# Router/LoRA-A logits stage of the AdaLN-FFN kernel: fold matrix, PE matmuls and PSUM layout, with the surrounding two-level Winograd pipeline

A Trainium2 kernel in Tile, reviewed for correctness before it was run.

## The reference

~~~python
import numpy as np
import jax
import jax.numpy as jnp
def _softmax(x, axis=-1):
    return jax.nn.softmax(x, axis=axis)
def _gelu(x):
    return jax.nn.gelu(x, approximate=True)
def _silu(x):
    return jax.nn.silu(x)
def _sigmoid(x):
    return jax.nn.sigmoid(x)
def _layernorm(x, axis=-1, eps=1e-05):
    m = jnp.mean(x, axis=axis, keepdims=True)
    v = jnp.var(x, axis=axis, keepdims=True)
    return (x - m) / jnp.sqrt(v + eps)
def _scatter_add(tgt, idx, src, axis=0):
    return tgt.at[idx].add(src)
def _segment_sum(src, seg, n):
    return jax.ops.segment_sum(src, seg, n)
kernel_name = 'mk_adaln_ffn_d1_seqx_r2_033c92'
def setup_inputs(seed: int=0):
    np.random.seed(seed)
    _w = jnp.asarray
    def _rec_inputs():
        import jax
        import jax.numpy as jnp
        _rk = jax.random.key(seed)
        x = -0.000125 + 0.9999 * jax.random.normal(jax.random.fold_in(_rk, 1), (32, 128, 2048), jnp.float32)
        _lenS = 128 - jax.random.randint(jax.random.fold_in(_rk, 7), (32,), 0, max(1, 128 // 4) + 1, jnp.int32)
        _lenS2 = 128 - jax.random.randint(jax.random.fold_in(_rk, 8), (32,), 0, max(1, 128 // 4) + 1, jnp.int32)
        condB_codebook = -0.0625 + 0.715345 * jax.random.normal(jax.random.fold_in(_rk, 11), (32,), jnp.float32)
        return (x, condB_codebook)
    x, condB_codebook = _rec_inputs()
    def _L0_cond_setup():
        import jax, jax.numpy as jnp
        import numpy as np
        GROUP = 128
        LORA_ALPHA = 32.0
        LORA_RANK = 64
        key = jax.random.key(seed)
        k1, k2, k3, k4 = jax.random.split(key, 4)
        O, I = (2048, 2048)
        x = jax.random.normal(k1, (4, 1024, I), dtype=jnp.float32)
        weight = jax.random.normal(k2, (O, I), dtype=jnp.float32) * 0.02
        wg = weight.reshape(O, I // GROUP, GROUP)
        scale_log = jnp.log(jnp.clip(jnp.max(jnp.abs(wg), axis=2, keepdims=True), 1e-05))
        codebook = jnp.array([-1.0, -0.25, 0.0, 1.0], dtype=jnp.float32)
        lora_A = jax.random.normal(k3, (LORA_RANK, I), dtype=jnp.float32) * 0.02
        lora_B = jax.random.normal(k4, (O, LORA_RANK), dtype=jnp.float32) * 0.02
        return {'x': x, 'weight': weight, 'scale_log': scale_log, 'codebook': codebook, 'lora_A': lora_A, 'lora_B': lora_B}
    _L0_cond_all = _L0_cond_setup()
    _L0_cond_in = {k: v for k, v in _L0_cond_all.items() if k in ('weight', 'scale_log', 'lora_A', 'lora_B')}
    del _L0_cond_all
    def _L0_ffn_setup():
        import jax, jax.numpy as jnp
        import numpy as np
        B, S, D, O, R, E = (4, 1024, 2048, 2048, 16, 8)
        SCALING = 32.0 / 16.0
        key = jax.random.key(seed)
        ks = jax.random.split(key, 7)
        x = jax.random.normal(ks[0], (B, S, D), dtype=jnp.float32)
        W_base = jax.random.normal(ks[1], (O, D), dtype=jnp.float32) * 0.02
        b_base = jnp.zeros((O,), dtype=jnp.float32)
        A_w = jax.random.normal(ks[2], (R, D), dtype=jnp.float32) * 0.02
        B_w = jax.random.normal(ks[3], (O, R), dtype=jnp.float32) * 0.02
        router_w = jax.random.normal(ks[4], (E, D), dtype=jnp.float32) * 0.02
        cores = jax.random.normal(ks[5], (E, R, R), dtype=jnp.float32)
        return {'x': x, 'W_base': W_base, 'b_base': b_base, 'A_w': A_w, 'B_w': B_w, 'router_w': router_w, 'cores': cores}
    _L0_ffn_all = _L0_ffn_setup()
    _L0_ffn_in = {k: v for k, v in _L0_ffn_all.items() if k in ('W_base', 'b_base', 'A_w', 'B_w', 'router_w', 'cores')}
    del _L0_ffn_all
    return {'x': x, 'condB_codebook': condB_codebook, 'L0_cond_weight': _L0_cond_in['weight'], 'L0_cond_scale_log': _L0_cond_in['scale_log'], 'L0_cond_lora_A': _L0_cond_in['lora_A'], 'L0_cond_lora_B': _L0_cond_in['lora_B'], 'L0_ffn_W_base': _L0_ffn_in['W_base'], 'L0_ffn_b_base': _L0_ffn_in['b_base'], 'L0_ffn_A_w': _L0_ffn_in['A_w'], 'L0_ffn_B_w': _L0_ffn_in['B_w'], 'L0_ffn_router_w': _L0_ffn_in['router_w'], 'L0_ffn_cores': _L0_ffn_in['cores']}
def reference(x, condB_codebook, L0_cond_weight, L0_cond_scale_log, L0_cond_lora_A, L0_cond_lora_B, L0_ffn_W_base, L0_ffn_b_base, L0_ffn_A_w, L0_ffn_B_w, L0_ffn_router_w, L0_ffn_cores):
    import jax
    import jax.numpy as jnp
    def _L0_cond_ref(x, weight, scale_log, codebook, lora_A, lora_B):
        import jax, jax.numpy as jnp
        import numpy as np
        GROUP = 128
        LORA_ALPHA = 32.0
        LORA_RANK = 64
        O, I = weight.shape
        lora_delta = lora_B @ lora_A * (LORA_ALPHA / LORA_RANK)
        cb = codebook / jnp.clip(jnp.max(jnp.abs(codebook)), 1e-08)
        scale = jnp.exp(scale_log)
        wg = (weight + lora_delta).reshape(O, I // GROUP, GROUP)
        normalized = wg / scale
        thresholds = (cb[:-1] + cb[1:]) * 0.5
        idx = jnp.searchsorted(thresholds, normalized, side='left')
        quantized = cb[idx]
        w = jax.lax.stop_gradient(quantized - normalized) + normalized
        w_q = (w * scale).reshape(O, I)
        w_eff = w_q + lora_delta
        return x @ w_eff.T
    def _L0_ffn_ref(x, W_base, b_base, A_w, B_w, router_w, cores):
        import jax, jax.numpy as jnp
        import numpy as np
        B, S, D, O, R, E = (4, 1024, 2048, 2048, 16, 8)
        SCALING = 32.0 / 16.0
        result = jnp.einsum('bsd,od->bso', x, W_base) + b_base
        ax = jnp.einsum('bsd,rd->bsr', x, A_w)
        probs = jax.nn.softmax(jnp.einsum('bsd,ed->bse', x, router_w), axis=-1)
        per_expert = jnp.einsum('bsr,erq->bseq', ax, cores)
        mixed = jnp.einsum('bseq,bse->bsq', per_expert, probs)
        result = result + jnp.einsum('bsr,or->bso', mixed, B_w) * SCALING
        return result
    x = x + _L0_ffn_ref(_L0_cond_ref(x, L0_cond_weight, L0_cond_scale_log, condB_codebook, L0_cond_lora_A, L0_cond_lora_B), L0_ffn_W_base, L0_ffn_b_base, L0_ffn_A_w, L0_ffn_B_w, L0_ffn_router_w, L0_ffn_cores)
    return x
_drawn_inputs = setup_inputs
def setup_inputs(seed=0):
    import zlib
    import numpy as np
    out = dict(_drawn_inputs(seed))
    spreads = {'L0_ffn_b_base': (0.0, 0.1)}
    factors = {}
    for name, (base, spread) in spreads.items():
        noise = np.random.default_rng([zlib.crc32(name.encode()), seed]).standard_normal(out[name].shape)
        drawn = base * np.exp(spread * noise) if base else spread * noise
        out[name] = jnp.asarray(drawn.astype(out[name].dtype))
    for name, factor in factors.items():
        out[name] = (out[name] * factor).astype(out[name].dtype)
    return out
~~~

## The kernel before

This version failed with a data race:

~~~text
PsumBankConflict: PSUM bank conflict (core 0): PE WRITE(ra_0_4648) and the earlier PE WRITE(ra_0_4648) both use PSUM bank 7, partitions 0-31, and nothing orders them: the earlier instruction is PE instruction #1940 and engine PE is only synchronized with PE instructions through #1904. PSUM collision: two Tensor Engine matmuls from different row tiles (stationary operands at SBUF partitions 0 and 64, tiling mode 64x128) write the same PSUM bank quadrant (partitions 0-127 and 0-127) without ordering. The PE array runs different row tiles of one tiling mode concurrently; on trn2 this is NRT error 1004 (PSUM_COLLISION) at 4 or more fp32 columns per matmul and silently wrong sums at 1-2 columns. Order the two with a semaphore wait, or put them on different banks. (neuron-cc's scheduler fences such pairs, in a pass concourse does not run; Tile serializes the accesses to each PSUM bank.)
Prior Instruction I-4652 :  PE Matmult out=[dt.float32@ra_0_4648_set+96:[[256, 128], [1, 32]]] in=[dt.float32@stack_4292_set:[[32, 64], [1, 32]], dt.float32@accs_0_4626_set+384:[[512, 64], [1, 128]]] start_tensor_calc=False stop_tensor_calc=False tile_size=(64, 128) tile_position=(0, 0) 
Current Instruction I-4653 :  PE Matmult out=[dt.float32@ra_0_4648_set+128:[[256, 128], [1, 32]]] in=[dt.float32@stack_4292_set+2048:[[32, 64], [1, 32]], dt.float32@accs_0_4626_set+32768:[[512, 64], [1, 128]]] start_tensor_calc=False stop_tensor_calc=False tile_size=(64, 128) tile_position=(64, 0) 
~~~

~~~python
from contextlib import ExitStack
import concourse.bass as bass
import concourse.tile as tile
from concourse import mybir
from concourse.bass import ts
from concourse.masks import make_identity
from concourse._compat import with_exitstack
F32 = mybir.dt.float32
BF16 = mybir.dt.bfloat16
U16 = mybir.dt.uint16
I32 = mybir.dt.int32
AF = mybir.ActivationFunctionType
ALU = mybir.AluOpType
AX = mybir.AxisListType
PSUM = bass.MemoryType.PSUM
DRAM = bass.MemoryType.DRAM
P = 128
BIG = 3.0e38
LORA_SCALE = 32.0 / 64.0
MIX_SCALE = 32.0 / 16.0
def quantizer_tables(nc, work, const, psum, cb):
    K = cb.shape[1]
    T = K - 1
    levels = K.bit_length() - 1
    assert K == 1 << levels
    top = work.tile([P, 1], F32, name="top")
    nc.vector.tensor_reduce(top, cb, AX.X, ALU.max, apply_absolute_value=True)
    nc.vector.tensor_scalar(top, top, 1e-8, None, ALU.max)
    rtop = work.tile([P, 1], F32, name="rtop")
    nc.vector.reciprocal(rtop, top)
    nc.vector.tensor_scalar(cb, cb, rtop, None, ALU.mult)
    t = work.tile([P, T], F32, name="t")
    nc.vector.tensor_tensor(t, cb[:, 0:T], cb[:, 1:K], ALU.add)
    nc.vector.tensor_scalar(t, t, 0.5, None, ALU.mult)
    lo = work.tile([P, 1], F32, name="lo0")
    hi = work.tile([P, 1], F32, name="hi0")
    nc.vector.memset(lo, -BIG)
    nc.vector.memset(hi, BIG)
    for d in range(levels):
        n = 1 << d
        first, apart = (K >> (d + 1)) - 1, K >> d
        node = t[:, first : first + (n - 1) * apart + 1 : apart]
        lo2 = work.tile([P, n, 2], F32, name=f"lo{d + 1}")
        hi2 = work.tile([P, n, 2], F32, name=f"hi{d + 1}")
        nc.vector.tensor_copy(lo2[:, :, 0], lo)
        nc.vector.tensor_tensor(lo2[:, :, 1], lo, node, ALU.max)
        nc.vector.tensor_tensor(hi2[:, :, 0], hi, node, ALU.min)
        nc.vector.tensor_copy(hi2[:, :, 1], hi)
        lo, hi = (a.rearrange("p n c -> p (n c)") for a in (lo2, hi2))
    before = work.tile([P, T, T], F32, name="before")
    nc.gpsimd.memset(before, 0.0)
    for m in range(1, T):
        nc.gpsimd.memset(before[:, m, 0:m], 1.0)
    place = work.tile([P, T], F32, name="place")
    nc.vector.tensor_reduce(place, before, AX.X, ALU.add)
    def inner(a, n):
        return a.unsqueeze(1).to_broadcast([P, n, a.shape[1]])
    def outer(a, n):
        return a.unsqueeze(2).to_broadcast([P, a.shape[1], n])
    less = work.tile([P, T, T], F32, name="less")
    nc.vector.tensor_tensor(less, inner(t, T), outer(t, T), ALU.is_equal)
    nc.vector.tensor_tensor(before, before, less, ALU.mult)
    nc.vector.tensor_tensor(less, inner(t, T), outer(t, T), ALU.is_lt)
    nc.vector.tensor_tensor(less, less, before, ALU.add)
    rank = work.tile([P, T], F32, name="rank")
    nc.vector.tensor_reduce(rank, less, AX.X, ALU.add)
    nc.vector.tensor_tensor(less, inner(rank, T), outer(place, T), ALU.is_equal)
    nc.vector.tensor_tensor(less, less, inner(t, T), ALU.mult)
    tsort = work.tile([P, T], F32, name="tsort")
    nc.vector.tensor_reduce(tsort, less, AX.X, ALU.add)
    leaf = work.tile([P, T, K], F32, name="leaf")
    below = work.tile([P, T, K], F32, name="below")
    nc.vector.tensor_tensor(leaf, outer(tsort, K), inner(lo, T), ALU.is_ge)
    nc.vector.tensor_tensor(below, outer(tsort, K), inner(hi, T), ALU.is_lt)
    nc.vector.tensor_tensor(leaf, leaf, below, ALU.mult)
    nc.vector.tensor_tensor(leaf, leaf, inner(cb, T), ALU.mult)
    step = psum.tile([P, T], F32, name="step")
    nc.vector.tensor_reduce(step, leaf, AX.X, ALU.add)
    neg_t = const.tile([P, T], F32, name="neg_t")
    nc.vector.tensor_scalar(neg_t, tsort, -1.0, 0.0, ALU.mult, ALU.add)
    return neg_t, step
def exp_exact(nc, work, out, x):
    shape = list(x.shape)
    v = nc.vector
    v.tensor_scalar(x, x, -87.0, 88.0, ALU.max, ALU.min)
    k = work.tile(shape, F32, name="exp_k")
    half = 1.5 * 2.0**23
    v.tensor_scalar(k, x, 1.44269504088896341, half, ALU.mult, ALU.add)
    v.tensor_scalar(k, k, half, None, ALU.subtract)
    r = work.tile(shape, F32, name="exp_r")
    v.scalar_tensor_tensor(r, k, -0.693359375, x, ALU.mult, ALU.add)
    v.scalar_tensor_tensor(r, k, 2.12194440e-4, r, ALU.mult, ALU.add)
    y = work.tile(shape, F32, name="exp_y")
    v.tensor_scalar(y, r, 1.9875691500e-4, None, ALU.mult)
    for c in (1.3981999507e-3, 8.3334519073e-3, 4.1665795894e-2, 1.6666665459e-1, 5.0000001201e-1):
        v.scalar_tensor_tensor(y, y, c, r, ALU.add, ALU.mult)
    v.tensor_tensor(y, y, r, ALU.mult)
    v.tensor_tensor(y, y, r, ALU.add)
    bits = work.tile(shape, I32, name="exp_bits")
    v.tensor_scalar(bits, k, 127.0, float(1 << 23), ALU.add, ALU.mult)
    v.scalar_tensor_tensor(out, y, 1.0, bits.bitcast(F32), ALU.add, ALU.mult)
@with_exitstack
def adaln_ffn_kernel(
    ctx: ExitStack,
    tc: tile.TileContext,
    xT: bass.AP,
    codebook: bass.AP,
    weight: bass.AP,
    scale_log: bass.AP,
    lora_A: bass.AP,
    lora_B: bass.AP,
    lora_BT: bass.AP,
    wbT: bass.AP,
    bias: bass.AP,
    raT: bass.AP,
    bwT: bass.AP,
    cores: bass.AP,
    outT: bass.AP,
):
    nc = tc.nc
    D, N = xT.shape
    NS, _, NM, _ = weight.shape
    NQ = wbT.shape[0]
    OQ = wbT.shape[3]
    O = NQ * OQ
    NOB = O // P
    NI = D // P
    R = lora_A.shape[0]
    NRA = raT.shape[2]
    Q = bwT.shape[0]
    E = NRA - Q
    K = codebook.shape[0]
    T = K - 1
    F = NM * P
    RP = 32
    TG = 1024
    HT = TG // 2
    QT = TG // 4
    NG = N // TG
    NSUB = TG // P
    const = ctx.enter_context(tc.tile_pool(name="const", bufs=1))
    dram = ctx.enter_context(tc.tile_pool(name="dram", bufs=1, space=DRAM))
    rac = const.tile([P, NS, RP], F32, name="rac")
    nc.gpsimd.memset(rac, 0.0)
    wc_dram = [dram.tile([P, NS, OQ], F32, name=f"wc_dram{oq}") for oq in range(NQ)]
    with ExitStack() as sa:
        sa.enter_context(tc.manual_schedule())
        big = sa.enter_context(tc.tile_pool(name="big", bufs=NQ))
        psum_t = sa.enter_context(tc.tile_pool(name="psum_t", bufs=1, space=PSUM))
        psum_d = sa.enter_context(tc.tile_pool(name="psum_d", bufs=1, space=PSUM))
        psum_m = sa.enter_context(tc.tile_pool(name="psum_m", bufs=3, space=PSUM))
        ca = sa.enter_context(tc.tile_pool(name="ca", bufs=1))
        scale = ca.tile([P, NS, NM], F32, name="scale")
        rscale = ca.tile([P, NS, NM], F32, name="rscale")
        wpool = sa.enter_context(tc.tile_pool(name="wpool", bufs=2))
        lora_BT_sb = ca.tile([R, NM, P], F32, name="lora_BT_sb")
        strips = {}
        def load(s):
            w = wpool.tile([P, NM, P], F32, tag="w", name=f"w_{s}")
            nc.sync.dma_start(w, weight[s])
            la = wpool.tile([R, P], F32, tag="la", name=f"la_{s}", bufs=3)
            nc.sync.dma_start(la, lora_A[:, ts(s, P)])
            strips[s] = {"w": w, "la": la}
        with tc.tile_pool(name="tables", bufs=1) as tables:
            log = tables.tile([P, NS * NM], F32, name="log")
            nc.scalar.dma_start(log, scale_log.rearrange("p s m -> p (s m)"))
            nc.scalar.dma_start(lora_BT_sb, lora_BT.rearrange("r (m p) -> r m p", p=P))
            cb = const.tile([P, K], F32, name="cb")
            nc.sync.dma_start(cb, codebook.partition_broadcast(P))
            load(0)
            load(1)
            exp_exact(nc, tables, scale.rearrange("p s m -> p (s m)"), log)
            nc.vector.reciprocal(rscale, scale)
            neg_t, step = quantizer_tables(nc, tables, const, psum_t, cb)
        apool = sa.enter_context(tc.tile_pool(name="apool", bufs=3))
        mpool = sa.enter_context(tc.tile_pool(name="mpool", bufs=2))
        spool = sa.enter_context(tc.tile_pool(name="spool", bufs=2))
        lora_B_sb = ca.tile([P, NM, R], F32, name="lora_B_sb")
        nc.sync.dma_start(lora_B_sb, lora_B.rearrange("(m p) r -> p m r", p=P))
        ra_sb = ca.tile([P, NM, NRA], F32, name="ra_sb")
        nc.sync.dma_start(ra_sb, raT)
        wb = []
        for oq in range(NQ):
            b = big.tile([P, NM, OQ], F32, tag="big", name=f"wb_{oq}")
            for h in range(2):
                m = ts(h, NM // 2)
                (nc.sync if h == 0 else nc.scalar).dma_start(b[:, m, :], wbT[oq][:, m, :])
            wb.append(b)
        def delta(s):
            d = psum_d.tile([P, NM, P], F32, tag="d", name=f"d_{s}")
            for m in range(NM):
                nc.tensor.matmul(
                    d[:, m, :], lora_BT_sb[:, m, :], strips[s]["la"], start=True, stop=True
                )
            strips[s]["d"] = d
        def normalize(s):
            w = strips[s]["w"]
            a = apool.tile([P, NM, P], F32, tag="a", name=f"a_{s}")
            nc.gpsimd.tensor_copy(a.rearrange("p m i -> p (m i)"), cb[:, 0:1].to_broadcast([P, F]))
            strips[s]["a"] = a
            nc.vector.scalar_tensor_tensor(
                w, strips[s]["d"], LORA_SCALE, w, ALU.mult, ALU.add
            )
            nc.gpsimd.tensor_tensor(
                w, w, rscale[:, s, :].unsqueeze(2).to_broadcast([P, NM, P]), ALU.mult
            )
        def quantize(s, at):
            q = strips[s]["w"].rearrange("p m i -> p (m i)")
            a = strips[s]["a"].rearrange("p m i -> p (m i)")
            for r in range(T):
                above = mpool.tile([P, F], BF16, tag="above", name=f"above_{s}_{r}")
                nc.scalar.activation(above, q, AF.Relu, bias=neg_t[:, r : r + 1])
                nc.vector.copy_predicated(
                    a, above.bitcast(U16), step[:, r : r + 1].to_broadcast([P, F])
                )
                for do in at.get(r, []):
                    do()
        def straight_through(s):
            w, a = strips[s]["w"], strips[s]["a"]
            nc.gpsimd.tensor_tensor(a, a, w, ALU.subtract)
            nc.gpsimd.tensor_tensor(a, a, w, ALU.add)
            nc.gpsimd.tensor_tensor(
                a, a, scale[:, s, :].unsqueeze(2).to_broadcast([P, NM, P]), ALU.mult
            )
        lora_c = ca.tile([R, O + NRA], F32, name="lora_c")
        def columns(oq):
            return slice(oq * OQ, (oq + 1) * OQ) if oq < NQ else slice(O, O + NRA)
        def rhs(oq, m):
            return wb[oq][:, m, :] if oq < NQ else ra_sb[:, m, :]
        def lora_columns(oq):
            c = columns(oq)
            n = c.stop - c.start
            ps = psum_m.tile([P, OQ], F32, tag="m", name=f"lc_{oq}")
            for m in range(NM):
                nc.tensor.matmul(
                    ps[:R, :n], lora_B_sb[:, m, :], rhs(oq, m), start=(m == 0), stop=(m == NM - 1)
                )
            nc.scalar.mul(lora_c[:, c], ps[:R, :n], LORA_SCALE)
        def multiply(s, oq):
            c = columns(oq)
            n = c.stop - c.start
            ps = psum_m.tile([P, OQ], F32, tag="m", name=f"m_{s}_{oq}")
            for m in range(NM):
                nc.tensor.matmul(
                    ps[:, :n], strips[s]["a"][:, m, :], rhs(oq, m), start=(m == 0), stop=False
                )
            nc.tensor.matmul(ps[:, :n], strips[s]["la"], lora_c[:, c], start=False, stop=True)
            strips[s][oq] = ps
        def keep(s, oq):
            ps = strips[s][oq]
            if oq == NQ:
                nc.scalar.copy(rac[:, s, 0:NRA], ps[:, :NRA])
                return
            out = spool.tile([P, OQ], F32, tag="out", name=f"out_{s}_{oq}")
            nc.scalar.copy(out, ps)
            nc.sync.dma_start(wc_dram[oq][:, s, :], out)
        order = [NQ] + list(range(NQ))
        delta(0)
        normalize(0)
        for s in range(NS):
            at = {}
            def behind(r, f, *args):
                at.setdefault(r, []).append(lambda: f(*args))
            if s + 1 < NS:
                if s > 0:
                    load(s + 1)
                delta(s + 1)
                behind(14, normalize, s + 1)
            if s > 0:
                for k, oq in enumerate(order):
                    behind(6 * k, multiply, s - 1, oq)
                    if k < NQ:
                        behind(min(6 * k + 13, T - 1), keep, s - 1, oq)
                if s > 1:
                    behind(6, keep, s - 2, order[NQ])
            elif s == 0:
                for k in range(NQ + 1):
                    behind(26 + k, lora_columns, k)
            quantize(s, at)
            straight_through(s)
        keep(NS - 2, order[NQ])
        for oq in order:
            multiply(NS - 1, oq)
            keep(NS - 1, oq)
    OUTER = [1, 5, 6, 2, 3, 7, 4]
    INNER = [1, 6, 2, 5, 7, 3, 4]
    slot = {m: i for i, m in enumerate(OUTER)}
    SPARE = len(OUTER)
    NK = NS // 4
    HB = NK * 2
    s_dram = dram.tile([7, 7, P, NK, OQ], F32, name="s_dram")
    with ExitStack() as sc:
        sc.enter_context(tc.manual_schedule())
        yp = sc.enter_context(tc.tile_pool(name="yp", bufs=1))
        zp = sc.enter_context(tc.tile_pool(name="zp", bufs=1))
        queues = [nc.sync, nc.scalar]
        for g in range(NK):
            y = yp.tile([P, 8, 2, 2, OQ], F32, tag="y", name=f"y_{g}")
            for n, (k, ph, ih) in enumerate(
                [(slot[4], 1, 1), (SPARE, 1, 0), (slot[1], 0, 0), (slot[2], 0, 1)]
            ):
                for b in range(2):
                    s = (2 * ih + b) * NK + g
                    for a in range(2):
                        queues[(a + b) % 2].dma_start(y[:, k, b, a, :], wc_dram[2 * ph + a][:, s, :])
            flat = y.rearrange("p k b a o -> p k (b a o)")
            def w(m):
                return flat[:, SPARE if m == 0 else slot[m], :]
            nc.vector.tensor_tensor(w(5), w(0), w(4), ALU.add)
            nc.vector.tensor_tensor(w(6), w(5), w(1), ALU.subtract)
            nc.gpsimd.tensor_tensor(w(7), w(1), w(0), ALU.subtract)
            nc.vector.tensor_tensor(w(3), w(2), w(6), ALU.subtract)
            w11, w21, w12, w22 = (y[:, 0:7, b, a, :] for b in range(2) for a in range(2))
            z = {m: zp.tile([P, 7, OQ], F32, tag=f"z{m}", name=f"z{m}_{g}") for m in (5, 6, 7, 3)}
            nc.vector.tensor_tensor(z[5], w21, w22, ALU.add)
            nc.vector.tensor_tensor(z[6], z[5], w11, ALU.subtract)
            nc.gpsimd.tensor_tensor(z[7], w11, w21, ALU.subtract)
            nc.vector.tensor_tensor(z[3], w12, z[6], ALU.subtract)
            z |= {1: w11, 2: w12, 4: w22}
            for n, m in enumerate((1, 2, 4, 5, 6, 3, 7)):
                for k in range(7):
                    queues[(n + k) % 2].dma_start(s_dram[k, m - 1, :, g, :], z[m][:, k, :])
    ctx.enter_context(tc.manual_schedule())
    cbp = ctx.enter_context(tc.tile_pool(name="cbp", bufs=1))
    xp = ctx.enter_context(tc.tile_pool(name="xp", bufs=1))
    tp = ctx.enter_context(tc.tile_pool(name="tp", bufs=1))
    stp = ctx.enter_context(tc.tile_pool(name="stp", bufs=3))
    mp = ctx.enter_context(tc.tile_pool(name="mp", bufs=1))
    up = ctx.enter_context(tc.tile_pool(name="up", bufs=1))
    cp = ctx.enter_context(tc.tile_pool(name="cp", bufs=3))
    xrp = ctx.enter_context(tc.tile_pool(name="xrp", bufs=2))
    rp = ctx.enter_context(tc.tile_pool(name="rp", bufs=1))
    ps_z = ctx.enter_context(tc.tile_pool(name="ps_z", bufs=3, space=PSUM))
    ps_m = ctx.enter_context(tc.tile_pool(name="ps_m", bufs=2, space=PSUM))
    ident = cbp.tile([P, P], F32, name="ident")
    make_identity(nc, ident)
    ones = cbp.tile([P, 1], F32, name="ones")
    nc.vector.tensor_reduce(ones, ident[:, Q : P : RP], AX.X, ALU.add)
    stack = cbp.tile([P, RP], F32, name="stack")
    nc.vector.tensor_reduce(stack, ident.rearrange("p (j c) -> p c j", c=RP), AX.X, ALU.add)
    cores_sb = cbp.tile([P, 4, RP], F32, name="cores_sb")
    nc.gpsimd.memset(cores_sb, 0.0)
    bw_sb = cbp.tile([P, NOB // 4, P], F32, name="bw_sb")
    for j in range(4):
        nc.scalar.dma_start(cores_sb[:, j, 0:Q], cores)
        for rows, what in ((slice(RP * j, RP * j + Q), bwT), (slice(RP * j + Q, RP * j + Q + 1), bias)):
            nc.scalar.dma_start(bw_sb[rows], what.rearrange("q (n j p) -> q j n p", j=4, p=P)[:, j])
    xTr = xT.rearrange("(c p) t -> p c t", p=P)
    outr = outT.rearrange("(c p) t -> p c t", p=P)
    state = {}
    live = {}
    def load_x(tag, g, ih, th):
        x = xp.tile([P, HB, HT], F32, tag=tag, name=f"{tag}_{g}_{ih}{th}")
        for h in range(2):
            c = ts(h, HB // 2)
            nc.sync.dma_start(x[:, c], xTr[:, ts(2 * ih + h, HB // 2), ts(2 * g + th, HT)])
        live[tag] = x
    def load_s(n):
        k, m = OUTER[n // 7 % 7], INNER[n % 7]
        s = stp.tile([P, NK, OQ], F32, tag="s", name=f"s_{n}")
        nc.sync.dma_start(s, s_dram[slot[k], m - 1])
        state["s", n] = s
    def blk(x, a, b):
        return x[:, a * NK : (a + 1) * NK, b * QT : (b + 1) * QT]
    def outer(out, in0, in1, piece):
        c = ts(piece, HB // 4)
        nc.vector.tensor_tensor(live[out][:, c], live[in0][:, c], live[in1][:, c], ALU.subtract)
    OPERAND = {1: "xA", 5: "xB", 6: "xC", 2: "xA", 3: "xB", 7: "xA", 4: "xC"}
    def inner(n, t):
        x = live[OPERAND[OUTER[n % 7]]]
        out = tp.tile([P, NK, QT], F32, tag=f"t{t}", name=f"t{t}_{n}")
        state["t", n, t] = out
        in0, in1 = {
            1: lambda: (blk(x, 0, 1), blk(x, 0, 0)),
            2: lambda: (blk(x, 1, 1), state["t", n, 1]),
            3: lambda: (blk(x, 1, 1), blk(x, 0, 1)),
            4: lambda: (state["t", n, 2], blk(x, 1, 0)),
        }[t]()
        nc.vector.tensor_tensor(out, in0, in1, ALU.subtract)
    def product(n):
        o, m = n // 7, INNER[n % 7]
        x = live[OPERAND[OUTER[o % 7]]]
        rhs = {1: (0, 0), 2: (1, 0), 3: (1, 1)}.get(m)
        rhs = blk(x, *rhs) if rhs else state["t", o, {4: 4, 5: 1, 6: 2, 7: 3}[m]]
        s = state["s", n]
        more = m in (2, 3)
        key = {1: "a", 2: "a", 6: "b", 5: "c", 3: "c", 7: "d", 4: "e"}[m]
        if not more:
            state["z", o, key] = ps_z.tile([P, NK, QT], F32, tag="z", name=f"z_{n}")
        z = state["z", o, key]
        per = 512 // QT
        for c in range(NK):
            for k in range(NK):
                nc.tensor.matmul(
                    z[:, c, :],
                    s[:, k, ts(c, P)],
                    rhs[:, k, :],
                    start=not more and k == 0 and c % per == 0,
                    stop=k == NK - 1 and c % per == per - 1,
                    skip_group_check=True,
                )
    def bufs(g):
        return {t: state.get((t, g)) for t in ("M1", "M5", "U2", "C12")}
    def new(t, g):
        state[t, g] = mp.tile([P, HB, HT], F32, tag=t, name=f"{t}_{g}")
        return state[t, g]
    def temp(t, o):
        state[t, o] = up.tile([P, NK, QT], F32, tag=t, name=f"{t}_{o}")
        return state[t, o]
    def block(g, o, a, b, ps, how):
        kind = OUTER[o % 7]
        add = ALU.subtract if kind == 4 else ALU.add
        t = {1: "M1", 5: "M5", 6: "U2", 2: "M1", 3: "C12", 7: "U2", 4: "U2"}[kind]
        dst = blk(state[t, g], a, b)
        if kind in (1, 5):
            nc.scalar.copy(dst, ps) if how is None else how(dst)
        elif kind == 6:
            m1 = blk(state["M1", g], a, b)
            if how is None:
                nc.vector.tensor_tensor(dst, ps, m1, ALU.add)
            else:
                how(dst)
                nc.gpsimd.tensor_tensor(dst, dst, m1, ALU.add)
        elif how is None:
            nc.vector.tensor_tensor(dst, dst, ps, add)
        else:
            c = cp.tile([P, NK, QT], F32, tag="c", name=f"c_{o}_{a}{b}")
            how(c)
            nc.gpsimd.tensor_tensor(dst, dst, c, add)
    def after(n):
        o, m = n // 7, INNER[n % 7]
        g = o // 7
        z = {k: state.get(("z", o, k)) for k in "abcde"}
        if m == 1:
            if OUTER[o % 7] in (1, 5, 6):
                new({1: "M1", 5: "M5", 6: "U2"}[OUTER[o % 7]], g)
            nc.scalar.copy(temp("m1", o), z["a"])
        elif m == 6:
            nc.vector.tensor_tensor(temp("u2", o), z["b"], state["m1", o], ALU.add)
        elif m == 2:
            block(g, o, 0, 0, z["a"], None)
        elif m == 5:
            nc.scalar.copy(temp("m5", o), z["c"])
        elif m == 7:
            nc.vector.tensor_tensor(temp("u3", o), z["d"], state["u2", o], ALU.add)
            block(
                g, o, 1, 1, None,
                lambda d: nc.gpsimd.tensor_tensor(d, state["u3", o], state["m5", o], ALU.add),
            )
        elif m == 3:
            block(
                g, o, 0, 1, None,
                lambda d: nc.vector.tensor_tensor(d, z["c"], state["u2", o], ALU.add),
            )
        elif m == 4:
            block(
                g, o, 1, 0, None,
                lambda d: nc.vector.tensor_tensor(d, state["u3", o], z["e"], ALU.subtract),
            )
    def join(t, g, parts):
        u = state["U2", g]
        m5 = state["M5", g]
        out = new("C12", g) if t == "C12" else m5
        for a in range(2):
            for b in range(2):
                nc.gpsimd.tensor_tensor(blk(out, a, b), blk(u, a, b), blk(m5, a, b), ALU.add)
    def route(g, tag, ih, th):
        if (ih, th) == (0, 0):
            state["acc", g] = ps_m.tile([P, HT], F32, tag="m", name=f"acc_{g}")
        acc = state["acc", g]
        first, last = (ih == 0), (ih == 1)
        for c in range(HB):
            q = slice(RP * (2 * th + c % 2), RP * (2 * th + c % 2 + 1))
            nc.tensor.matmul(
                acc[q, :],
                rac[:, HB * ih + c, :],
                live[tag][:, c, :],
                start=first and c < 2,
                stop=last and c >= HB - 2,
                tile_position=(0, q.start),
                skip_group_check=True,
            )
    def route_out(g):
        accs = rp.tile([P, HT], F32, tag="accs", name=f"accs_{g}")
        nc.scalar.copy(accs, state["acc", g])
        state["accs", g] = accs
    def logits(g):
        ps = ps_m.tile([P, NSUB, RP], F32, tag="m", name=f"ra_{g}")
        for j in range(NSUB):
            h = slice(64 * (j // 4), 64 * (j // 4 + 1))
            nc.tensor.matmul(
                ps[:, j, :], state["accs", g][h, ts(j % 4, P)], stack[h, :], start=(j == 0), stop=(j == NSUB - 1),
                skip_group_check=True,
            )
        state["ra", g] = ps
    def softmax(g):
        ra = rp.tile([P, NSUB, NRA], F32, tag="ra", name=f"ra_sb_{g}")
        nc.vector.tensor_copy(ra, state["ra", g][:, :, 0:NRA])
        lg = ra[:, :, Q:NRA]
        stat = rp.tile([P, NSUB], F32, tag="stat", name=f"stat_{g}")
        nc.vector.tensor_reduce(stat, lg, AX.X, ALU.max)
        e = rp.tile([P, NSUB, E], F32, tag="e", name=f"e_{g}")
        nc.vector.tensor_tensor(e, lg, stat.unsqueeze(2).to_broadcast([P, NSUB, E]), ALU.subtract)
        nc.scalar.activation(e, e, AF.Exp)
        total = rp.tile([P, NSUB], F32, tag="total", name=f"total_{g}")
        nc.vector.tensor_reduce(total, e, AX.X, ALU.add)
        nc.vector.reciprocal(total, total)
        nc.vector.tensor_tensor(e, e, total.unsqueeze(2).to_broadcast([P, NSUB, E]), ALU.mult)
        z = rp.tile([P, NSUB, E, Q], F32, tag="zt", name=f"zt_{g}")
        for j in range(NSUB):
            nc.vector.tensor_tensor(
                z[:, j],
                e[:, j, :].unsqueeze(2).to_broadcast([P, E, Q]),
                ra[:, j, 0:Q].unsqueeze(1).to_broadcast([P, E, Q]),
                ALU.mult,
            )
        state["zt", g] = z.rearrange("p j e r -> p j (e r)")
    def flip(g, h):
        z = state["zt", g]
        ps = ps_m.tile([P, HT], F32, tag="m", name=f"zt_ps_{g}_{h}")
        for j in range(4):
            nc.tensor.transpose(ps[:, ts(j, P)], z[:, 4 * h + j, :], ident)
        nc.scalar.copy(z[:, 4 * h : 4 * h + 4, :].rearrange("p j c -> p (j c)"), ps)
    def mix(g, h):
        if h == 0:
            state["mx", g] = rp.tile([P, TG], F32, tag="mx", name=f"mx_{g}")
        ps = ps_m.tile([P, HT], F32, tag="m", name=f"mx_ps_{g}_{h}")
        zt = state["zt", g][:, 4 * h : 4 * h + 4, :].rearrange("p j c -> p (j c)")
        nc.tensor.matmul(ps, cores_sb.rearrange("p g q -> p (g q)"), zt, start=True, stop=True)
        nc.scalar.activation(
            state["mx", g][:, ts(h, HT)], ps, AF.Identity, bias=ones, scale=MIX_SCALE
        )
    def rest(t, g, ph, th, pair):
        out = state[t, g]
        c = slice(2 * pair, 2 * pair + 2)
        for d in range(2):
            ob = HB * ph + 2 * pair + d
            j = ob % 4
            ps = ps_m.tile([P, HT], F32, tag="m", name=f"r_{t}_{g}_{pair}{d}")
            nc.tensor.matmul(
                ps,
                bw_sb[RP * j : RP * j + Q + 1, ob // 4, :],
                state["mx", g][RP * j : RP * j + Q + 1, ts(th, HT)],
                start=True,
                stop=True,
            )
            state["r", d] = ps
        for d in range(2):
            o = out[:, 2 * pair + d, :]
            nc.vector.tensor_tensor(o, o, state["r", d], ALU.add)
        nc.gpsimd.tensor_tensor(out[:, c], out[:, c], state["xr", t, pair], ALU.add)
    def load_r(t, g, ph, th, pair):
        xr = xrp.tile([P, 2, HT], F32, tag="xr", name=f"xr_{t}_{g}_{pair}")
        nc.sync.dma_start(xr, xTr[:, HB * ph + 2 * pair : HB * ph + 2 * pair + 2, ts(2 * g + th, HT)])
        state["xr", t, pair] = xr
    def store(t, g, ph, th, pair):
        c = HB * ph + 2 * pair
        nc.sync.dma_start(outr[:, c : c + 2, ts(2 * g + th, HT)], state[t, g][:, 2 * pair : 2 * pair + 2])
    early, late = {}, {}
    def at(where, n, f, *args):
        where.setdefault(n, []).append((f, args))
    at(early, 0, lambda g: (route(g, "xA", 0, 0), route(g, "xB", 0, 1)))
    at(early, 1, lambda g: load_x("xC", g, 1, 1))
    at(early, 4, lambda g: route(g, "xC", 1, 1))
    at(early, 8, lambda g: load_x("xA", g, 1, 0))
    at(early, 11, lambda g: route(g, "xA", 1, 0))
    at(early, 15, lambda g: load_x("xB", g, 1, 1))
    at(early, 29, lambda g: load_x("xA", g, 0, 1))
    at(early, 43, lambda g: g + 1 < NG and (load_x("xA", g + 1, 0, 0), load_x("xB", g + 1, 0, 1)))
    for i in range(4):
        at(late, 1 + i, lambda g, i: outer("xB", "xB", "xA", i), i)
        at(late, 8 + i, lambda g, i: outer("xC", "xC", "xB", i), i)
        at(late, 22 + i, lambda g, i: outer("xC", "xC", "xA", i), i)
        at(late, 30 + i, lambda g, i: outer("xA", "xB", "xA", i), i)
    at(late, 11, route_out)
    at(late, 12, logits)
    at(late, 12, softmax)
    at(late, 15, lambda g: (flip(g, 0), flip(g, 1)))
    at(late, 17, lambda g: (mix(g, 0), mix(g, 1)))
    at(late, 21, lambda g: join("C12", g, None))
    at(late, 42, lambda g: join("C22", g, None))
    for t, n, ph, th in (("M1", 28, 0, 0), ("C12", 35, 0, 1), ("M5", 43, 1, 1), ("U2", 49, 1, 0)):
        for pair in range(4):
            at(late, n + pair - 1, lambda g, *a: load_r(a[0], g, *a[1:]), t, ph, th, pair)
            at(late, n + pair, lambda g, *a: rest(a[0], g, *a[1:]), t, ph, th, pair)
            at(late, n + pair + 2, lambda g, *a: store(a[0], g, *a[1:]), t, ph, th, pair)
    NP = 49
    total = NP * NG
    load_x("xA", 0, 0, 0)
    load_x("xB", 0, 0, 1)
    for n in range(3):
        load_s(n)
    for t in (1, 2):
        inner(0, t)
    def do(where, n):
        for g in range(NG):
            for f, args in where.get(n - NP * g, []):
                f(g, *args)
    for n in range(total + 8):
        do(early, n)
        o, j = n // 7, n % 7
        if n < total:
            product(n)
        do(late, n)
        if o < total // 7:
            if j == 0:
                inner(o, 3)
            if j == 2:
                inner(o, 4)
            if j in (5, 6) and o + 1 < total // 7:
                inner(o + 1, j - 4)
        if n + 3 < total and n < total:
            load_s(n + 3)
        if 1 <= n <= total:
            after(n - 1)
def _layouts(
    x, condB_codebook, L0_cond_weight, L0_cond_scale_log, L0_cond_lora_A, L0_cond_lora_B,
    L0_ffn_W_base, L0_ffn_b_base, L0_ffn_A_w, L0_ffn_B_w, L0_ffn_router_w, L0_ffn_cores,
):
    import numpy as np
    a = {k: np.asarray(v) for k, v in locals().items() if k != "np"}
    O, D = a["L0_cond_weight"].shape
    nm, ns, oq = O // P, D // P, 512
    ra = np.concatenate([a["L0_ffn_A_w"], a["L0_ffn_router_w"]], axis=0)
    return {
        "xT": a["x"].reshape(-1, D).T,
        "codebook": a["condB_codebook"],
        "weight": a["L0_cond_weight"].reshape(nm, P, ns, P).transpose(2, 1, 0, 3),
        "scale_log": a["L0_cond_scale_log"].reshape(nm, P, ns).transpose(1, 2, 0),
        "lora_A": a["L0_cond_lora_A"],
        "lora_B": a["L0_cond_lora_B"],
        "lora_BT": a["L0_cond_lora_B"].T,
        "wbT": a["L0_ffn_W_base"].T.reshape(nm, P, -1, oq).transpose(2, 1, 0, 3),
        "bias": a["L0_ffn_b_base"].reshape(1, -1),
        "raT": ra.T.reshape(nm, P, -1).transpose(1, 0, 2),
        "bwT": a["L0_ffn_B_w"].T,
        "cores": a["L0_ffn_cores"].reshape(-1, a["L0_ffn_cores"].shape[2]),
    }
def kernel(**inputs):
    import numpy as np
    import concourse.bacc as bacc
    from concourse.bass_utils import run_bass_kernel_spmd
    shape = np.asarray(inputs["x"]).shape
    nc = bacc.Bacc("TRN2", target_bir_lowering=False, num_devices=1)
    arrays, args = {}, []
    for name, v in _layouts(**inputs).items():
        v = np.ascontiguousarray(v)
        arrays[f"in_{name}"] = v
        args.append(
            nc.dram_tensor(f"in_{name}", v.shape, mybir.dt.from_np(v.dtype), kind="ExternalInput").ap()
        )
    n, d = shape[0] * shape[1], shape[2]
    args.append(nc.dram_tensor("outT", (d, n), F32, kind="ExternalOutput").ap())
    with tile.TileContext(nc) as tc:
        adaln_ffn_kernel(tc, *args)
    r = run_bass_kernel_spmd(nc, [arrays], core_ids=[0])
    return np.ascontiguousarray(r.results[0]["outT"].T).reshape(shape)
~~~

## The change

The routing product sits in four 32-partition groups of one accumulator, two groups per token half. The new code folds each pair with a full-height selection matrix `stack[P, 2, RP]`. One K=128 matmul per 128-token block then yields both token halves, and no logits matmul works from a 64-row tile any more. `softmax` reads the halves back through two strided copies, so the sub-block order `4*h + j` stays as before.

~~~diff
--- before.py
+++ after.py
@@ -335,10 +335,13 @@
     ident = cbp.tile([P, P], F32, name="ident")
     make_identity(nc, ident)
     ones = cbp.tile([P, 1], F32, name="ones")
     nc.vector.tensor_reduce(ones, ident[:, Q : P : RP], AX.X, ALU.add)
-    stack = cbp.tile([P, RP], F32, name="stack")
-    nc.vector.tensor_reduce(stack, ident.rearrange("p (j c) -> p c j", c=RP), AX.X, ALU.add)
+    stack = cbp.tile([P, 2, RP], F32, name="stack")
+    for h in range(2):
+        nc.vector.tensor_tensor(
+            stack[:, h], ident[:, 64 * h : 64 * h + RP], ident[:, 64 * h + RP : 64 * h + 64], ALU.add
+        )
     cores_sb = cbp.tile([P, 4, RP], F32, name="cores_sb")
     nc.gpsimd.memset(cores_sb, 0.0)
     bw_sb = cbp.tile([P, NOB // 4, P], F32, name="bw_sb")
     for j in range(4):
@@ -484,19 +487,18 @@
         accs = rp.tile([P, HT], F32, tag="accs", name=f"accs_{g}")
         nc.scalar.copy(accs, state["acc", g])
         state["accs", g] = accs
     def logits(g):
-        ps = ps_m.tile([P, NSUB, RP], F32, tag="m", name=f"ra_{g}")
-        for j in range(NSUB):
-            h = slice(64 * (j // 4), 64 * (j // 4 + 1))
+        ps = ps_m.tile([P, 4, 2, RP], F32, tag="m", name=f"ra_{g}")
+        for j in range(4):
             nc.tensor.matmul(
-                ps[:, j, :], state["accs", g][h, ts(j % 4, P)], stack[h, :], start=(j == 0), stop=(j == NSUB - 1),
-                skip_group_check=True,
+                ps[:, j], state["accs", g][:, ts(j, P)], stack, start=True, stop=True
             )
         state["ra", g] = ps
     def softmax(g):
         ra = rp.tile([P, NSUB, NRA], F32, tag="ra", name=f"ra_sb_{g}")
-        nc.vector.tensor_copy(ra, state["ra", g][:, :, 0:NRA])
+        for h in range(2):
+            nc.vector.tensor_copy(ra[:, 4 * h : 4 * h + 4, :], state["ra", g][:, :, h, 0:NRA])
         lg = ra[:, :, Q:NRA]
         stat = rp.tile([P, NSUB], F32, tag="stat", name=f"stat_{g}")
         nc.vector.tensor_reduce(stat, lg, AX.X, ALU.max)
         e = rp.tile([P, NSUB, E], F32, tag="e", name=f"e_{g}")
~~~

## The check

The check is the build for the chip, then a run in the instruction-level simulator with its race detector on. The run must end, and the outputs must be finite and agree with the reference within bounds. The ways it can end:

A. it passes
B. a data race: two accesses to the same memory (SBUF, PSUM or DRAM) that nothing orders, a PSUM bank conflict among them
C. a semaphore race: a wait that different increments can meet, or an increment or clear that is not ordered with a wait and can change what the wait sees
D. deadlock or hang: instructions wait on each other for ever, whether the build finds the cycle, the simulator stops, or the run times out
E. NaN or inf turns up in an output or on the way
F. wrong values: finite, but they differ from the reference by more than the check allows
G. a read of memory that was never written or still holds another tile's data, or an access out of bounds
H. the build refuses the kernel: no space, an operand or instruction that the hardware rules do not allow, or a check of the builder such as low-precision accumulation
I. the chip stops the program with an error

## The review, before the run

**Changed stage: fold and layout.** `stack[p,h,c] = ident[p,64h+c] + ident[p,64h+32+c]` is 1 exactly for groups 2h and 2h+1. `route` puts token half `th` into groups `2*th + c % 2`, so the sums are right. `ps[:, j]` holds tokens j·128 onward of both halves, and `ra[:, 4*h : 4*h + 4, :]` reads `[:, :, h, 0:NRA]`. The order is correct.

**Changed stage: uninitialised inputs.** All 128 rows of `accs` are now contracted. `rac` is memset to zero and M=32, so all four groups are fully written. Rows 24–31 of each group are zero.

**Row tiles and banks.** The four logits matmuls all have K=128, so the reported conflict is gone. Each is a complete start/stop group. A later start clears only written-bits, not data (Trainium skill, "PSUM — Partial Sum Buffer"), and `delta` already packs four such groups per bank. In `rest`, row tiles 0/32/64/96 go to separate `ps_m` tiles. A slot is reused only after the DVE add has read it, which orders PE against PE. Banks: `ps_z` takes 3×2 and `ps_m` 2, total 8. Slot demand is unchanged from a version that already built.

**Build.** The 3-D contiguous matmul operands match in shape. This is a small risk.

**Later routing stages.** `flip`, `mix` and the bias row (`ones` at partitions 16, 48, 80, 112) check out. `bw_sb` rows beyond 17 in each group are never read.

**Winograd algebra.** S, T and U at both levels match the standard form. The x reloads at early 8, 15, 29 and 43 follow the last use of each tile.

**Least trusted: the trip order around `join`.** The earlier failure stopped right after PE instruction #1940, inside logits at n=12. Nothing scheduled later had been exercised. Each trip runs `product(n)`, then `do(late, n)`, and only at the end `after(n - 1)`.

- Outer product o=2 (kind 6, which builds U2) covers n=14..20. With `INNER = [1, 6, 2, 5, 7, 3, 4]`, n=20 is m=4.
- The m=4 branch is the only writer of block (1,0): `block(g, o, 1, 0, None, ...)`. It runs as `after(20)`, at the end of trip 21.
- `at(late, 21, lambda g: join("C12", g, None))` runs earlier in trip 21. It reads all four blocks through `blk(u, a, b)`, (1,0) included.

At g=0 the join therefore reads `U2[:, 4:8, 0:256]` before any instruction of that tile has written it. U2's other blocks are written by `after(16)`, `after(18)` and `after(19)`, all in time. Dependencies follow program order, so this becomes a read followed by a later write. No semaphore will repair it.

**What those bytes hold.** The final stage uses about 202 KB per partition. By pool order U2 lies near 126–142 KB, past the roughly 120 KB of the S-transform stage. The first stage filled about 205 KB there (`big` 128 KB, then `ca`, `wpool`, `apool` and others). The bytes still belong to first-stage tiles, so the simulator should refuse the read.

`join("C22")` at late 42 has the same off-by-one against `after(41)`. There U2 block (1,0) lacks M7, which would give finite wrong values, but it comes later. The `rest` calls avoid the problem: pairs 0 and 1 touch only a=0 blocks, and pairs 2 and 3 come two trips later.

**Ordering hazards.** Slot reuse, in-place `outer`, and the `m1`/`u2`/`m5`/`u3` temporaries are ordered by tracked dependencies. No race was found.

Chances: A 7%, B 3%, C 1%, D 2%, E 11%, F 5%, G 67%, H 3%, I 1%.

Forecast: G

## The result

The version read memory that it had not written, or went out of bounds.

~~~text
RuntimeError: Attempt to read data for sbuf tensor U2_0_4760 (id: 730) accessed memory that's potentially conflicting with
  - lora_BT_sb_88 (line 156, id: 9)
  - lora_B_sb_233 (line 178, id: 43)
~~~

## The repair

A later version passed the same check. Against the failing version:

~~~diff
--- before.py
+++ after.py
@@ -579,9 +579,9 @@
     at(late, 12, softmax)
     at(late, 15, lambda g: (flip(g, 0), flip(g, 1)))
     at(late, 17, lambda g: (mix(g, 0), mix(g, 1)))
-    at(late, 21, lambda g: join("C12", g, None))
-    at(late, 42, lambda g: join("C22", g, None))
-    for t, n, ph, th in (("M1", 28, 0, 0), ("C12", 35, 0, 1), ("M5", 43, 1, 1), ("U2", 49, 1, 0)):
+    at(late, 22, lambda g: join("C12", g, None))
+    at(late, 43, lambda g: join("C22", g, None))
+    for t, n, ph, th in (("M1", 29, 0, 0), ("C12", 36, 0, 1), ("M5", 44, 1, 1), ("U2", 50, 1, 0)):
         for pair in range(4):
             at(late, n + pair - 1, lambda g, *a: load_r(a[0], g, *a[1:]), t, ph, th, pair)
             at(late, n + pair, lambda g, *a: rest(a[0], g, *a[1:]), t, ph, th, pair)
~~~

## Why

**Cause.** The fault is a one-trip error in the schedule, in lines the change did not touch:

- `at(late, 21, lambda g: join("C12", g, None))`
- in the main loop, `do(late, n)` comes before `after(n - 1)`.

**Who writes U2.** Outer product o=2 has `OUTER[2] = 6`, so its blocks go to U2. It covers n=14 to 20. With `INNER = [1, 6, 2, 5, 7, 3, 4]`, the writers in code order for group 0 are:

- n=16 (m=2) writes block (0,0), by `after(16)` in trip 17.
- n=18 (m=7) writes block (1,1), by `after(18)` in trip 19.
- n=19 (m=3) writes block (0,1), by `after(19)` in trip 20.
- n=20 (m=4) writes block (1,0), by `after(20)` at the end of trip 21.

**Who reads it.** `do(late, 21)` runs earlier in trip 21 and issues the four adds of `join`. The third, a=1 and b=0, reads `blk(u, 1, 0)`. The first writer of that block in this group is still to come in program order. Tracked dependencies can only turn this into a read followed by a later write.

**Why the message names those two tiles.** Assume pools are laid out in code order.

- In the last stage, const takes about 2.3 KB, `cbp` 3.4, `xp` 48, `tp` 16 and `stp` 24. M1 and M5 take 16 each. U2 then starts near 125.7 KB.
- Block (1,0) lies in chunks 4 to 7, which is U2's upper 8 KB, about 133.7 to 141.7 KB.
- In the first stage, const and `big` end near 130.3 KB. `scale` and `rscale` add 2 KB. `lora_BT_sb` is then about 132.3 to 140.3 KB, and `lora_B_sb` about 140.3 to 144.3 KB.

The upper half of U2 meets exactly `lora_BT_sb` and `lora_B_sb`, and no tile of `big`. The middle stage ends near 122 KB, so it never overwrote these bytes. A read of the lower half would have named other tiles.

**The change under test.** The new `stack`, `logits` and `softmax` have no part in this. They removed the PSUM conflict at late 12, and by the count the run then reached trip 21. Both `join` lines stand unchanged in the earlier version.

**The repair.**

- `at(late, 22, ... join("C12" ...))` removes the reported fault. By trip 22, `after(20)` has run, so all four blocks are written before the read. C12 is next touched by `after(30)` and U2 by `after(37)`, so nothing is overwritten early. This cures the order rather than quieting the check.
- `at(late, 43, ... join("C22" ...))` removes a sibling fault. For o=5 (kind 7), block (1,0) is accumulated by `after(41)` at the end of trip 42, after the old join at late 42. That read would have been of written but incomplete data. No run above reached a verdict on it.
- The shift of the `rest` starts (28, 35, 43, 49 to 29, 36, 44, 50) does not bear on the reported read. The old starts look safe by count. Pairs 0 and 1 touch only a=0 blocks, and pairs 2 and 3 come two and three trips later. At 43 the moved join is registered before `rest`. Keeping the old starts with the new joins was not run.

**Not settled.** The message does not name the instruction or the trip. These come from the count and the layout arithmetic. The repair changed all three lines at once, so no run shows each line's effect alone.

## On a chip

Yes, by the code (not run on a chip): the join would add whatever bytes lay in U2 block (1,0). For group 0 those are, by the layout above, leftovers of the first-stage LoRA tiles (`lora_BT_sb` has 64 rows, so on partitions 64–127 its bytes hold whatever lay there before), and for later groups old U2 contents, so that block of C12 and of the output would be wrong with no error expected. The C22 join would also lack one product there.

## The review in hindsight

The review chose G and named the cause. The step that decided it was to place reader and writer inside one trip: the m=4 branch "runs as `after(20)`, at the end of trip 21", while the join "runs earlier in trip 21". It also saw that dependencies follow program order, so "No semaphore will repair it."

It looked beyond the changed lines because the earlier failure stopped inside logits, leaving everything later unexercised.

The layout estimate was right too. It put U2 near 126–142 KB, past the middle stage, over first-stage bytes such as `ca`, and so expected a refused read. The tool named two `ca` tiles. The sibling fault at late 42, which it called finite but later, is also moved in the repair. No flaw that bears on the forecast shows; its stage totals of about 202 and 205 KB come out some 2 KB low by the tile shapes.

## What to carry to other kernels

When a fix removes an early failure, the code behind the old stopping point has not been tested yet, so review it as new. In a hand-scheduled pipeline, write out the order of phases inside one trip and compare each consumer's trip with the phase that writes its last block. Tracked dependencies follow code order: a consumer placed one phase too early reads old bytes, and the waits drawn from that order do not mend it. Check sibling entries with the same offset as well, since an accumulating one can read written but incomplete data.
